# A change to a kernel

A Trainium2 kernel in raw Bass. Each change is traced through the code before it is run; then its result is given, and at the end why.

## The inputs

From the reference program:

~~~python
kernel_name = 'mk_seq_preln_d1_jaxref_r8_72e79f'
~~~

The reference program's inputs, by name, type and shape:

~~~text
L0_attn_x: float32 [2, 1024, 128]
L0_attn_W_attn: float32 [128, 384]
L0_attn_b_attn: float32 [384]
L0_attn_W_proj: float32 [128, 128]
L0_attn_b_proj: float32 [128]
L0_ffn_Wg: float32 [8, 128]
L0_ffn_W1: float32 [8, 512, 128]
L0_ffn_b1: float32 [8, 512]
L0_ffn_Wo: float32 [128, 256]
L0_ffn_bo: float32 [128]
~~~

## The kernel

This version passes the check below. Parts that the changes do not touch are left out, as marked.

~~~python
import concourse.bass as bass
from concourse import mybir
from contextlib import ExitStack
F32 = mybir.dt.float32
F32R = mybir.dt.float32r
U32 = mybir.dt.uint32
ALU = mybir.AluOpType
ACT = mybir.ActivationFunctionType
AX = mybir.AxisListType
P = 128
B, T, C = 2, 1024, 128
H, DH = 16, 8
WIN, POOLED, LEVELS = 64, 8, 4
NB = T // WIN
GH = 4
NG = H // GH
UNITS = B * NG
LK = LEVELS * POOLED
TT = T // P
SLOTS = 3
HR = GH * DH
VC = HR + GH
SR = SLOTS * HR
E, HID = 8, 256
TOPK = 2
LN_EPS, GATE_EPS = 1e-5, 1e-9
QSCALE = 1.0 / float(DH) ** 0.5
PAD = WIN
C_IDENT = 0
C_BAND = C_IDENT + P
C_POOLW = C_BAND + WIN
C_DEN = C_POOLW + 1
C_IOTA = C_DEN + GH
C_SPREAD = C_IOTA + E
C_HEAD = C_SPREAD + P
C_COLS = C_HEAD + GH
def shape_constants(np):
    c = np.zeros((P, C_COLS), np.float32)
    c[:, C_IDENT:C_IDENT + P] = np.eye(P)
    key, qry = np.arange(P)[:, None], np.arange(WIN)[None, :]
    c[:, C_BAND:C_BAND + WIN] = np.where((key > qry) & (key <= qry + WIN), np.finfo(np.float32).max, 0.0)
    weight = POOLED * 2.0 ** ((np.arange(P) % LK) // POOLED)
    c[:, C_POOLW] = weight
    for j in range(GH):
        c[j * LK:(j + 1) * LK, C_DEN + j] = weight[:LK]
    c[:, C_IOTA:C_IOTA + E] = np.arange(E)
    c[0:H, C_SPREAD:C_SPREAD + C] = np.arange(C)[None, :] // DH == np.arange(H)[:, None]
    for r in range(SR + 2 * GH):
        c[r, C_HEAD + r % GH] = 1.0
    return c
def weights_by_input(np, inputs):
    def paired(w, bias):
        rows = np.array(w, np.float32)
        rows[C - 1] = bias
        last = np.array(np.broadcast_to(w[C - 1], w.shape), np.float32)
        last[C - 1] = 0.0
        return rows, last
    def by_row(w):
        w = np.array(w, np.float32)
        for t in range(2):
            part = w[..., t * C:(t + 1) * C]
            part[...] = part.reshape(part.shape[:-1] + (NG, GH, DH)).swapaxes(-1, -2).reshape(part.shape).copy()
        return w
    wqkv, wqkv_last = paired(by_row(inputs["L0_attn_W_attn"]), by_row(inputs["L0_attn_b_attn"]))
    w1, w1_last = paired(np.asarray(inputs["L0_ffn_W1"]).transpose(2, 0, 1).reshape(C, E * 2 * HID), np.asarray(inputs["L0_ffn_b1"]).reshape(-1))
    wg, wg_last = paired(np.asarray(inputs["L0_ffn_Wg"]).T, 0.0)
    wo = np.asarray(inputs["L0_ffn_Wo"]).T.reshape(2, P, C).transpose(1, 0, 2)
    return {
        "x": inputs["L0_attn_x"], "wqkv": np.stack([wqkv, wqkv_last], 1), "w_proj": inputs["L0_attn_W_proj"], "b_proj": inputs["L0_attn_b_proj"],
        "wg": np.stack([wg, wg_last], 1), "w1": np.stack([w1.reshape(C, E, 2 * HID), w1_last.reshape(C, E, 2 * HID)], 2), "wo": wo,
        "b_o": inputs["L0_ffn_bo"], "shape_constants": shape_constants(np),
    }
GENERAL = {"xT", "qk", "kp", "v", "pv", "guard", "shiftT", "spread", "proj", "x2T", "gatelog", "hidT", "y"}
ACT_LAST = {"v", "hidT"}
ACT_FIRST = {"xT", "qk", "kp", "x2T"}
LAG = 3
GUARD_AT = [2, 0, 0, 5, 3, 1, 0]
HEADS_AT = {(u, (5 if u == NG - 1 else 6) + j): [(u + 2, j)] for u in range(UNITS - 2) if u + 2 != NG for j in range(GH)}
HEADS_AT.update({(NG - 1, 0): [(NG, 0), (NG, 1)], (NG - 1, 1): [(NG, 2), (NG, 3)]})
HEADS_BY_DVE = [("heads", 0, 2), ("heads", 0, 3)]
SPU = 2 + NB // 2
def schedule():
# ... lines 83 to 87 left out
    def mask():
        s.append(("mask",) + unmasked.pop(0))
    def attend():
        u, k = local.pop(0)
        s.append(("out", u, k))
        if k % 4 == 1:
            s.extend(norms)
            norms.clear()
        if k % 4 == 3:
            norms.append(("values", u, k // 4))
        if k == NB // 2 - 1:
            norms.append(("norm", u))
# ... lines 100 to 113 left out
    for u in range(UNITS):
# ... lines 115 to 133 left out
        if u % NG == NG - 1:
            mask()
            while local:
                if len(local) == 1 and u == NG - 1:
                    s.append(("pv", 1))
                attend()
            if u == UNITS - 1:
                s += norms + [("gate", 0, 3)]
            norms.clear()
    beside = {
        (0, 4): [("rden", 1)], (1, 4): [("spread", 1, 0), ("spread", 1, 1)], (3, 1): [("proj", 1, 0)],
        (3, 3): [("stat2", 1, 0)], (3, 5): [("proj", 1, 1)], (4, 2): [("stat2", 1, 1)], (4, 6): [("apply2", 1, 0)],
        (4, 7): [("apply2", 1, 1)], (5, 2): [("x2T", 1, 0)], (5, 4): [("x2T", 1, 1)], (6, 0): [("gatelog", 1, 0)],
# ... lines 147 to 149 left out
    for t in range(B * TT):
        for e in range(E):
            s.append(("hidden", t, e))
            s += beside.get((t, e), [])
            if t and e == 5:
                s.append(("hidT", t - 1))
            if t and e == 7:
                s.append(("y", t - 1))
    return s + [("hidT", B * TT - 1), ("y", B * TT - 1)]
SCHEDULE = schedule()
GEN = [s for s in SCHEDULE if s[0] in GENERAL]
GEN_AT = {s: n for n, s in enumerate(GEN)}
GEN_BANKS = 3
SCORE_BANKS = 3
HID_BANKS = 5
P_RING = 5
SIG_RING, TMP_RING = 3, 5
LAST_BY_PE = 2
LAST_EXPERTS = [(B * TT - 1, e) for e in range(E - LAST_BY_PE, E)]
STAGES = 3
LN_TILES = TT // 2
def build(nc, x_d, wqkv_d, wproj_d, bproj_d, wg_d, w1_d, wo_d, bo_d, const_d, out_d):
    ctx = ExitStack()
    with ctx:
        def sb(name, shape, dt=F32):
            return ctx.enter_context(nc.sbuf_tensor(name, shape, dt))
        def sem(name):
            return ctx.enter_context(nc.semaphore(name))
        const = sb("const", [P, C_COLS])
        ident = const[:, C_IDENT:C_IDENT + P]
        band = const[:, C_BAND:C_BAND + WIN]
        xres = sb("xres", [P, B * TT, C])
        xnorm = sb("xnorm", [P, B * TT, C])
        attT = sb("attT", [P, T])
        denom = sb("denom", [P, T])
        wqkv = attT[:, 0:6 * C].rearrange("p (n c) -> p n c", n=2)
        wqkv_hi = sb("wqkv_hi", [P, 3 * C], F32R)
        wqkv_lo = sb("wqkv_lo", [P, 3 * C], F32R)
        dcomp = sb("dcomp", [P, P])
# ... lines 189 to 194 left out
        pool_sum = [sb(f"pool_sum{l}", [P, T // (POOLED << l)]) for l in range(LEVELS)]
        xpool = sb("xpool", [P, NB, LEVELS, POOLED])
        xpool_hi = sb("xpool_hi", [P, NB, LK], F32R)
        xpool_lo = sb("xpool_lo", [P, NB, LK], F32R)
        arena = sb("arena", [P, 4, T], F32R)
        q_hi, q_lo, k_hi, k_lo = (arena[:, n, :] for n in range(4))
        kpool_hi = sb("kpool_hi", [P, NB * LK], F32R)
        kpool_lo = sb("kpool_lo", [P, NB * LK], F32R)
        vwin = sb("vwin", [P, NB, C])
        vpool = sb("vpool", [P, NB, NG, VC])
        qst = [sb(f"qst{i}", [P, T], F32R) for i in range(2)]
        qmk = [sb(f"qmk{i}", [P, GH, T], F32R) for i in range(2)]
# ... lines 207 to 209 left out
        vaug = [sb(f"vaug{i}", [P, NB // 2, GH, VC]) for i in range(2)]
        work = sb("work", [P, P_RING * 512 + 2 * NB * WIN])
        prob = [work[:, i * 512:(i + 1) * 512].rearrange("p (c j q) -> p c j q", c=2, j=GH) for i in range(P_RING)]
        probp = [work[:, P_RING * 512 + i * T:P_RING * 512 + (i + 1) * T].rearrange("p (c q) -> p c q", q=WIN) for i in range(2)]
# ... lines 214 to 223 left out
        w1_stage = [sb("w1_stage", [P, 2, 2 * HID]), sb("w1_stage2", [P, 2, 2 * HID]), xnorm[:, 0:TT, :].rearrange("p (n t) c -> p n (t c)", n=2)]
        w1T_hi = qmk[0][:, :, :].rearrange("p a (b n) -> p (a b) n", b=2)
        w1T_lo = arena[:, :, :].rearrange("p a (b n) -> p (a b) n", b=2)
        woT = sb("woT", [P, 2, C])
# ... lines 228 to 230 left out
        x2T = [(xT_hi, xT_lo), (kst[0], kst[1])]
        glog = sb("glog", [P, TT, E])
        gtop = sb("gtop", [P, TT, 8])
        gidx = sb("gidx", [P, TT, 8], U32)
        gidx_f = sb("gidx_f", [P, TT, TOPK])
        gexp = sb("gexp", [P, TT, E])
        gsel = sb("gsel", [P, 2, TT, E])
        gsum = sb("gsum", [P, 4, TT])
        comb = sb("comb", [P, B * TT, E])
        csum = sb("csum", [P, B * TT])
        ring = [work[:, i * HID:(i + 1) * HID] for i in range(SIG_RING + TMP_RING + 4)]
        sig, gtmp = ring[0:SIG_RING], ring[SIG_RING:SIG_RING + TMP_RING]
        gacc = ring[SIG_RING + TMP_RING:SIG_RING + TMP_RING + 2]
        hidT = [r.rearrange("p (a q) -> p a q", a=2) for r in ring[SIG_RING + TMP_RING + 2:]]
        ybias = sb("ybias", [P, C])
        yout = [sb(f"yout{i}", [P, C]) for i in range(2)]
        bank = [ctx.enter_context(nc.psum_tensor(f"bank{i}", [P, 512], F32)) for i in range(8)]
        def gen_bank(step):
            return bank[5 + GEN_AT[step] % GEN_BANKS]
        x_in = [sem(f"x_in{b}") for b in range(3)]
        const_in, wqkv_in, late_in = sem("const_in"), sem("wqkv_in"), sem("late_in")
        w1_in = [sem(f"w1_in{i}") for i in range(STAGES)]
        mask_done = sem("mask_done")
        xt_ready = sem("xt_ready")
        den_in, rden_ready, rden_in = sem("den_in"), sem("rden_ready"), sem("rden_in")
        zero_ready = sem("zero_ready")
        ones_ready = sem("ones_ready")
        heads_ready = sem("heads_ready")
        wqkv_ready = sem("wqkv_ready")
        gen_full = sem("gen_full")
        gen_hi = sem("gen_hi")
        gen_dve = sem("gen_dve")
        gen_act = sem("gen_act")
        veps_ready, rstd_ready, nmr_ready = sem("veps_ready"), sem("rstd_ready"), sem("nmr_ready")
        xn_ready, ln2_ready = sem("xn_ready"), sem("ln2_ready")
        xb_ready = sem("xb_ready")
        pool_ready = sem("pool_ready")
        shift_ready = sem("shift_ready")
        qst_in = [sem(f"qst_in{i}") for i in range(2)]
        kst_in = [sem(f"kst_in{i}") for i in range(2)]
        qmk_in = [sem(f"qmk_in{i}") for i in range(2)]
        pv_act = sem("pv_act")
        pkm_ready = sem("pkm_ready")
        shift_in = [sem(f"shift_in{i}") for i in range(2)]
        pks_in = sem("pks_in")
        score_full, exp_done, out_done, norm_done, vaug_ready = (sem(n) for n in ("score_full", "exp_done", "out_done", "norm_done", "vaug_ready"))
        w1_whole, w1_high, w1_ready = sem("w1_whole"), sem("w1_high"), sem("w1_ready")
        wg_ready = sem("wg_ready")
        gsub_ready, gexp_ready = sem("gsub_ready"), sem("gexp_ready")
        hid_full, sig_done, hid_done, acc_done = (sem(n) for n in ("hid_full", "sig_done", "hid_done", "acc_done"))
        out_sent = [sem(f"out_sent{i}") for i in range(2)]
        dve_step, pool_step = sem("dve_step"), sem("pool_step")
        def wait_gen_done(eng, step):
            kind = step[0] in ACT_LAST
            n = sum((s[0] in ACT_LAST) == kind for s in GEN[:GEN_AT[step] + 1])
            eng.wait_ge(gen_act if kind else gen_dve, n)
        def wait_gen_full(eng, step):
            eng.wait_ge(gen_full, GEN_AT[step] + 1)
        def wait_gen_hi(eng, step):
            eng.wait_ge(gen_hi, sum(s[0] in ACT_FIRST for s in GEN[:GEN_AT[step] + 1]))
        def wait_unit_loads(eng, u, *sems):
            for pair, n in sems:
                eng.wait_ge(pair[u % 2], 16 * n * (u // 2 + 1))
        def pv_part(eng, bk, ci, j):
            src = slice(ci * LK, (ci + 1) * LK)
            out = vpool[j * LK:(j + 1) * LK, ci:NB:4, :, j * DH:(j + 1) * DH]
            val = bk[src, :].rearrange("p (c g x) -> p c g x", c=4, g=NG)[:, :, :, j * DH:(j + 1) * DH]
            weight = const[src, C_POOLW:C_POOLW + 1]
            if ci >= 2:
                return eng.activation(out, val, ACT.Copy, scale=weight)
            return eng.tensor_scalar(out, val, weight, None, ALU.mult)
        def head_columns(eng, u, j):
            eng.wait_ge(pks_in, 48 * (u + 1))
            if u >= 2:
                eng.wait_ge(score_full, (u - 2) * SPU + 2)
            out = pkm[u % 2][0:SR, :, j, :]
            src = pks[:, :].bitcast(F32).rearrange("p (c k) -> p c k", k=LK)
            mine = const[0:SR, C_HEAD + j:C_HEAD + j + 1]
            if ("heads", u, j) in HEADS_BY_DVE:
                eng.tensor_scalar(out, src, mine, None, ALU.mult).then_inc(pkm_ready, 1)
            else:
                eng.activation(out, src, ACT.Copy, scale=mine).then_inc(pkm_ready, 1)
        PV_PARTS = [(ci, j) for ci in range(2) for j in range(GH)]
        QST, KST, QMK, SHIFT = (qst_in, 3), (kst_in, 3), (qmk_in, 4), (shift_in, 2)
        block = ctx.enter_context(nc.Block())
        @block.sync
        def _(sp):
            xv = x_d.rearrange("b (t p) c -> b p t c", p=P)
            sp.dma_start(xres[:, 0:TT // 2, :], xv[0, :, 0:TT // 2, :]).then_inc(x_in[0], 16)
            sp.dma_start(xres[:, TT // 2:TT, :], xv[0, :, TT // 2:TT, :]).then_inc(x_in[1], 16)
            sp.dma_start(const[:, :], const_d).then_inc(const_in, 16)
            sp.dma_start(xres[:, TT:2 * TT, :], xv[1]).then_inc(x_in[2], 16)
            sp.dma_start(wproj[:, :], wproj_d).then_inc(late_in, 16)
# ... lines 324 to 327 left out
            def move(dst, src):
                return sp.dma_start(dst.bitcast(F32), src.bitcast(F32))
            def load_w1(n):
                sp.dma_start(w1_stage[n % STAGES][:, :, :], w1_d[:, n]).then_inc(w1_in[n % STAGES], 16)
            def load_queries(u):
                b, g, s = u // NG, u % NG, u % 2
                rows = slice(g * HR, (g + 1) * HR)
                wait_gen_done(sp, ("qk", b, 0, 1))
                if u >= 2:
                    sp.wait_ge(score_full, (u - 2) * SPU + 2)
                    wait_unit_loads(sp, u - 2, QMK)
                for n, src in enumerate((q_hi, q_hi, q_lo)):
                    move(qst[s][n * HR:(n + 1) * HR, :], src[rows, :]).then_inc(qst_in[s], 16)
            def load_pooled(u):
                b, g, s = u // NG, u % NG, u % 2
                rows = slice(g * HR, (g + 1) * HR)
                if u:
                    sp.wait_ge(pkm_ready, GH * u)
                wait_gen_done(sp, ("kp", b))
                for n, src in enumerate((kpool_hi, kpool_lo, kpool_hi)):
                    move(pks[n * HR:(n + 1) * HR, :], src[rows, :]).then_inc(pks_in, 16)
            def load_stacks(u):
                load_queries(u)
                load_pooled(u)
            def load_keys(u):
                g, s = u % NG, u % 2
                rows = slice(g * HR, (g + 1) * HR)
                wait_gen_done(sp, ("qk", u // NG, 1, 1))
                if u >= 2:
                    sp.wait_ge(score_full, (u - 1) * SPU)
                for n, src in enumerate((k_hi, k_lo, k_hi)):
                    move(kst[s][n * HR:(n + 1) * HR, PAD:], src[rows, :]).then_inc(kst_in[s], 16)
            def load_head_queries(u):
                s = u % 2
                wait_unit_loads(sp, u, QST)
                if u < 2:
                    sp.wait_ge(zero_ready, 2 * u + 2)
                for j in range(GH):
                    move(qmk[s][j:SR:GH, j, :], qst[s][j:SR:GH, :]).then_inc(qmk_in[s], 16)
            def load_local(u):
                load_keys(u)
                load_head_queries(u)
            def load_shift(u):
                s = u % 2
                wait_gen_done(sp, ("shiftT", u))
                move(qmk[s][SR:SR + 2, :, :], nshiftT[:, :]).then_inc(shift_in[s], 16)
                move(qst[s][SR:SR + 2 * GH, :], nshiftT[:, :]).then_inc(shift_in[s], 16)
            def load_denominators(b):
                sp.wait_ge(norm_done, NG * (b + 1))
                for g in range(NG):
                    sp.dma_start(dcomp[g * HR:(g + 1) * HR, :], denom[g * HR:g * HR + GH, :]).then_inc(den_in, 16)
            def load_reciprocals(b):
                sp.wait_ge(rden_ready, b + 1)
                sp.dma_start(rden, dcomp[:, :]).then_inc(rden_in, 16)
# ... lines 382 to 420 left out
        def _(gp):
            steps = [0]
            def then(ins):
                steps[0] += 1
                ins.then_inc(pool_step, 1)
                gp.wait_ge(pool_step, steps[0])
            then(gp.memset(nhalf[:, :], -0.5))
            def rstd_of(n):
                cols = slice(LN_TILES * (n % 2), LN_TILES * (n % 2 + 1))
                gp.wait_ge(veps_ready, n + 1)
                gp.tensor_tensor(rstd[:, cols], veps[:, cols], nhalf[:, cols], ALU.pow).then_inc(rstd_ready, 1)
                if n >= 2 * B:
                    gp.wait_ge(rstd_ready, n + 1)
                    then(gp.tensor_tensor(nmr[:, cols], mv[:, cols, 0], rstd[:, cols], ALU.mult))
                    gp.tensor_scalar(nmr[:, cols], nmr[:, cols], -1.0, None, ALU.mult).then_inc(nmr_ready, 1)
            def add_bproj(b):
                gp.wait_ge(xn_ready, 2 * (b + 1))
                gp.wait_ge(late_in, 80)
                gp.tensor_tensor(xres[:, b * TT:(b + 1) * TT, :], xres[:, b * TT:(b + 1) * TT, :],
                                 bproj_b[:, :].unsqueeze(1).broadcast_to([P, TT, C]), ALU.add).then_inc(xb_ready, 1)
            def values_of(hu):
                u, h = hu // 2, hu % 2
                b, g = u // NG, u % NG
# ... lines 444 to 446 left out
                if hu >= 2:
                    gp.wait_ge(out_done, 4 * (hu - 1))
                half = NB // 2
                for j in range(GH):
# ... lines 451 to 453 left out
            def blank_keys(i):
                then(gp.memset(kst[i][:, 0:PAD].bitcast(F32), 0.0))
                gp.memset(kst[i][SR:SR + 2, :].bitcast(F32), 1.0).then_inc(zero_ready, 1)
                gp.wait_ge(zero_ready, 2 * i + 1)
            def blank_queries(i):
                gp.memset(qmk[i][:, :, :].bitcast(F32), 0.0).then_inc(zero_ready, 1)
                gp.wait_ge(zero_ready, 2 * i + 2)
            gp.memset(xnorm[:, :, C - 1:C], 1.0).then_inc(ones_ready, 1)
# ... lines 462 to 478 left out
            def whole_w1(n):
                st = w1_stage[n % STAGES]
                gp.wait_ge(w1_in[n % STAGES], 16 * (n // STAGES + 1))
                gp.tensor_tensor(st[:, 0, :], st[:, 0, :], st[:, 1, :], ALU.subtract).then_inc(w1_whole, 1)
# ... lines 483 to 506 left out
        def _(act):
# ... lines 508 to 514 left out
            for step in SCHEDULE:
# ... lines 516 to 536 left out
                elif kind == "v":
                    _, b, n = step
                    wait_gen_full(act, step)
                    if b:
                        act.wait_ge(vaug_ready, UNITS)
                    full = gen_bank(step)[:, :].rearrange("p (w c) -> p w c", w=4)
                    act.activation(vwin[:, 8 * n + 1:8 * n + 8:2, :], full, ACT.Copy)
                    act.activation(vwin[WIN:P, 8 * n:8 * n + 7:2, :], full[0:WIN], ACT.Copy)
                    k = 4 if n == 0 else 3
                    act.activation(vwin[0:WIN, 8 * n + 2:8 * n + 2 * k + 1:2, :], full[WIN:P, 0:k, :], ACT.Copy).then_inc(gen_act, 1)
                elif kind == "w1":
                    n = step[1]
# ... lines 549 to 572 left out
                elif kind == "score":
                    _, u, i = step
                    act.wait_ge(score_full, sc + 1)
                    if i < 2:
                        if u >= 2:
                            act.wait_ge(out_done, 8 * (u - 1))
                        act.activation(probp[u % 2][:, 8 * i:8 * (i + 1), :],
                                       bank[sc % SCORE_BANKS][:, :].rearrange("p (c q) -> p c q", q=WIN), ACT.Exp).then_inc(exp_done, 1)
                    else:
                        if lo >= P_RING:
                            act.wait_ge(out_done, lo - P_RING + 1)
                        act.activation(prob[lo % P_RING][:, :, :, :],
                                       bank[sc % SCORE_BANKS][:, :].rearrange("p (c j q) -> p c j q", c=2, j=GH), ACT.Exp).then_inc(exp_done, 1)
                        lo += 1
                    sc += 1
                elif kind == "norm":
# ... lines 589 to 594 left out
                    for e in range(2):
                        blocks = ob[:, :].rearrange("p (k q) -> p k q", q=WIN)
                        act.activation(by_parity[0][g * HR:(g + 1) * HR, :, e, :], blocks[64 * e:64 * e + HR], ACT.Copy)
                        ins = act.activation(by_parity[1][g * HR:g * HR + GH, :, e, :], blocks[64 * e + HR:64 * e + VC], ACT.Copy)
                    ins.then_inc(norm_done, 1)
                elif kind == "gate" and step[2] == 0:
                    act.wait_ge(gsub_ready, step[1] + 1)
                    act.activation(gexp[:, :, :], gexp[:, :, :], ACT.Exp).then_inc(gexp_ready, 1)
                elif kind == "hidden":
                    act.wait_ge(hid_full, hn + 1)
                    if hn == 0:
                        act.wait_ge(out_done, 8 * UNITS)
                    if hn >= SIG_RING:
                        act.wait_ge(hid_done, hn - SIG_RING + 1)
                    act.activation(sig[hn % SIG_RING][:, :], bank[hn % HID_BANKS][:, HID:2 * HID], ACT.Sigmoid).then_inc(sig_done, 1)
                    hn += 1
                elif kind == "hidT":
# ... lines 612 to 618 left out
        def _(dve):
            steps = [0]
            def then(ins):
                steps[0] += 1
                ins.then_inc(dve_step, 1)
                dve.wait_ge(dve_step, steps[0])
            def statistics(tiles):
                done = lns[0] - 1
                if done > 0:
                    dve.wait_ge(xn_ready, min(done, 2 * B))
                if done > 2 * B:
                    dve.wait_ge(ln2_ready, done - 2 * B)
                o = LN_TILES * (lns[0] % 2)
                for i, t in enumerate(tiles):
# ... lines 633 to 639 left out
            def normalise(tiles):
                o = LN_TILES * (lns[1] % 2)
                lns[1] += 1
                dve.wait_ge(rstd_ready, lns[1])
                for i, t in enumerate(tiles):
                    ins = dve.tensor_scalar(xnorm[:, t, 0:C - 1], xres[:, t, 0:C - 1], mv[:, o + i, 0:1], rstd[:, o + i:o + i + 1], ALU.subtract, ALU.mult)
                return ins
            def tiles_of(b, n):
                return range(b * TT + 4 * n, b * TT + 4 * n + 4)
            lns = [0, 0]
            def weights():
                dve.wait_ge(wqkv_in, 16)
                then(dve.tensor_tensor(wqkv[:, 0, :], wqkv[:, 0, :], wqkv[:, 1, :], ALU.subtract))
                then(dve.tensor_copy(wqkv_hi[:, :], wqkv[:, 0, :]))
                dve.tensor_tensor(wqkv_lo[:, :], wqkv[:, 0, :], wqkv_hi[:, :].bitcast(F32), ALU.subtract).then_inc(wqkv_ready, 1)
            def weight_columns():
                then(dve.tensor_copy(vpool[:, :, :, HR:VC].rearrange("p c g d -> p (c g) d"),
                                     const[:, C_DEN:C_DEN + GH].unsqueeze(1).broadcast_to([P, NB * NG, GH])))
            def gate(b, part):
                tiles = slice(b * TT, (b + 1) * TT)
                if part == 0:
                    wait_gen_done(dve, ("gatelog", b, 3))
                    for t in range(TT):
                        ins = dve.max(gtop[:, t, :], glog[:, t, :])
                    then(ins)
                    dve.tensor_tensor(gexp[:, :, :], glog[:, :, :], gtop[:, :, 0:1].broadcast_to([P, TT, E]), ALU.subtract).then_inc(gsub_ready, 1)
                if part == 1:
                    for t in range(TT):
                        ins = dve.max_index(gidx[:, t, :], gtop[:, t, :], glog[:, t, :])
                    then(ins)
                    then(dve.tensor_copy(gidx_f[:, :, :], gidx[:, :, 0:TOPK]))
                    for k in range(TOPK):
                        ins = dve.tensor_tensor(gsel[:, k, :, :], gidx_f[:, :, k:k + 1].broadcast_to([P, TT, E]),
                                                const[:, C_IOTA:C_IOTA + E].unsqueeze(1).broadcast_to([P, TT, E]), ALU.is_equal)
                    then(ins)
                if part == 2:
                    dve.wait_ge(gexp_ready, b + 1)
                    then(dve.tensor_reduce(gsum[:, 0, :], gexp[:, :, :], AX.X, ALU.add))
                    then(dve.reciprocal(gsum[:, 1, :], gsum[:, 0, :]))
                    dve.tensor_tensor(gexp[:, :, :], gexp[:, :, :], gsum[:, 1, :].unsqueeze(2).broadcast_to([P, TT, E]), ALU.mult)
                    then(dve.tensor_tensor(gsel[:, 0, :, :], gsel[:, 0, :, :], gsel[:, 1, :, :], ALU.add))
                    then(dve.tensor_tensor(gexp[:, :, :], gexp[:, :, :], gsel[:, 0, :, :], ALU.mult))
                if part == 3:
                    then(dve.tensor_reduce(gsum[:, 2, :], gexp[:, :, :], AX.X, ALU.add))
                    then(dve.tensor_scalar(gsum[:, 2, :], gsum[:, 2, :], GATE_EPS, None, ALU.add))
                    then(dve.reciprocal(gsum[:, 3, :], gsum[:, 2, :]))
                    then(dve.tensor_tensor(comb[:, tiles, :], gexp[:, :, :], gsum[:, 3, :].unsqueeze(2).broadcast_to([P, TT, E]), ALU.mult))
                    then(dve.tensor_reduce(csum[:, tiles], comb[:, tiles, :], AX.X, ALU.add))
            dve.memset(xT_hi[:, 0:PAD].bitcast(F32), 0.0)
            dve.memset(xT_lo[:, 0:PAD].bitcast(F32), 0.0)
            dve.memset(vpool[:, :, :, 0:HR].rearrange("p c g d -> p (c g) d"), 0.0)
            then(dve.memset(xpool[:, :, :, :], 0.0))
            hn = lo = 0
            for step in SCHEDULE:
                kind = step[0]
                if kind in GENERAL and kind not in ACT_LAST:
                    bk = gen_bank(step)
                    (wait_gen_hi if kind in ACT_FIRST else wait_gen_full)(dve, step)
                if kind == "weights":
                    weights()
                elif kind == "weight columns":
                    weight_columns()
                elif kind == "stat":
                    _, b, n = step
                    dve.wait_ge(x_in[n if b == 0 else 2], 16)
                    statistics(tiles_of(b, n))
                elif kind == "apply":
                    normalise(tiles_of(*step[1:])).then_inc(xn_ready, 1)
                elif kind == "xT":
                    _, b, n = step
                    if b:
# ... lines 711 to 715 left out
                elif kind == "pool":
                    wait_gen_done(dve, ("xT", step[1], 1))
                    for l in range(1, LEVELS):
                        pair = pool_sum[l - 1][:, :].rearrange("p (a two) -> p a two", two=2)
# ... lines 720 to 738 left out
                elif kind == "pv":
# ... lines 740 to 745 left out
                    pv_part(dve, bk, *PV_PARTS[-1]).then_inc(gen_dve, 1)
                elif kind == "guard":
                    _, u, m = step
                    if u and m == 0:
                        dve.wait_ge(shift_ready, u)
                    sc = bk[:, :].rearrange("p (i c j l k) -> p i c j l k", i=2, c=2, l=LEVELS, k=POOLED)
# ... lines 752 to 754 left out
                    mx = lmax[:, 2 * m:2 * m + 2, :, 0]
                    dve.tensor_reduce(mx[0:WIN, :, :], sc[0:WIN, :, 0, :, 0, :], AX.X, ALU.max)
                    dve.tensor_reduce(mx[WIN:P, :, :], sc[WIN:P, :, 1, :, 0, :], AX.X, ALU.max).then_inc(gen_dve, 1)
                elif kind == "shift":
                    u = step[1]
                    wait_gen_done(dve, ("guard", u, 3))
                    if u:
                        wait_gen_full(dve, ("shiftT", u - 1))
                    then(dve.tensor_reduce(nshift[:, :, :].rearrange("p j i -> p i j"), lmax[:, :, :, :], AX.X, ALU.min, negate=True))
                    then(dve.tensor_copy(nshift_parts[:, 0, :, :], nshift[:, :, :]))
                    dve.tensor_tensor(nshift_parts[:, 1, :, :], nshift[:, :, :], nshift_parts[:, 0, :, :].bitcast(F32), ALU.subtract)\
                       .then_inc(shift_ready, 1)
                elif kind == "shiftT":
                    u = step[1]
                    if u:
                        wait_unit_loads(dve, u - 1, SHIFT)
                    dve.tensor_copy(nshiftT[:, :], bk[0:2 * GH * TT, 0:P]).then_inc(gen_dve, 1)
                elif step in HEADS_BY_DVE:
                    head_columns(dve, *step[1:])
                elif kind == "mask":
                    _, u, k = step
                    dve.wait_ge(exp_done, u * SPU + 2 + k + 1)
                    dve.tensor_tensor(prob[lo % P_RING][:, :, :, :].rearrange("p c j q -> p (c j) q"),
                                      prob[lo % P_RING][:, :, :, :].rearrange("p c j q -> p (c j) q"),
                                      band.unsqueeze(1).broadcast_to([P, 2 * GH, WIN]), ALU.min).then_inc(mask_done, 1)
                    lo += 1
                elif kind == "rden":
                    dve.wait_ge(den_in, 16 * NG * (step[1] + 1))
                    dve.reciprocal(dcomp[:, :], dcomp[:, :]).then_inc(rden_ready, 1)
                elif kind == "spread":
                    _, b, h = step
                    cols = slice(512 * h, 512 * (h + 1))
                    dve.wait_ge(norm_done, NG * (b + 1))
                    dve.tensor_tensor(attT[:, cols], attT[:, cols], bk[:, :], ALU.mult).then_inc(gen_dve, 1)
                elif kind == "proj":
                    _, b, n = step
                    tiles = slice(b * TT + 4 * n, b * TT + 4 * n + 4)
                    dve.wait_ge(xb_ready, b + 1)
                    dve.tensor_tensor(xres[:, tiles, :], xres[:, tiles, :], bk[:, :].rearrange("p (t c) -> p t c", t=4), ALU.add)\
                       .then_inc(gen_dve, 1)
# ... lines 795 to 798 left out
                elif kind == "w1":
                    n = step[1]
                    if n == 0:
                        wait_unit_loads(dve, UNITS - 1, QST, KST)
                        wait_unit_loads(dve, UNITS - 2, QST, KST)
                    dve.wait_ge(w1_high, n + 1)
                    dve.tensor_tensor(w1T_lo[:, n, :], w1_stage[n % STAGES][:, 0, :], w1T_hi[:, n, :].bitcast(F32), ALU.subtract).then_inc(w1_ready, 1)
# ... lines 806 to 819 left out
                elif kind == "hidden":
                    _, t, e = step
                    dve.wait_ge(sig_done, hn + 1)
                    if e == 0:
                        if t >= 2:
                            wait_gen_full(dve, ("hidT", t - 2))
                        dst = gacc[t % 2]
                    else:
                        m = t * (E - 1) + e - 1
                        if m >= TMP_RING:
                            dve.wait_ge(acc_done, m - TMP_RING + 1)
                        dst = gtmp[m % TMP_RING]
                    dve.scalar_tensor_tensor(dst[:, :], bank[hn % HID_BANKS][:, 0:HID], comb[:, t, e:e + 1], sig[hn % SIG_RING][:, :],
                                             ALU.mult, ALU.mult).then_inc(hid_done, 1)
                    hn += 1
                elif kind == "y":
                    t = step[1]
                    if t >= 2:
                        dve.wait_ge(out_sent[t % 2], 16 * (t // 2))
                    if t:
                        wait_gen_done(dve, ("y", t - 1))
                    then(dve.scalar_tensor_tensor(ybias[:, :], bo_b[:, :], csum[:, t:t + 1], xres[:, t, :], ALU.mult, ALU.add))
                    dve.tensor_tensor(yout[t % 2][:, :], ybias[:, :], bk[:, 0:C], ALU.add).then_inc(gen_dve, 1)
        @block.tensor
        def _(pe):
            def split3(out, lhs, rhs, start=True, stop=True):
                pe.matmul(out, lhs[0], rhs[0], start=start, stop=False)
                pe.matmul(out, lhs[0], rhs[1], start=False, stop=False)
                return pe.matmul(out, lhs[1], rhs[0], start=False, stop=stop)
            wq, wk, wv = (tuple(w[:, t * C:(t + 1) * C] for w in (wqkv_hi, wqkv_lo)) for t in range(3))
            sc = lo = hn = 0
            for step in SCHEDULE:
                kind = step[0]
                if kind in GENERAL:
                    bk = gen_bank(step)
                    n = GEN_AT[step]
                    if n >= GEN_BANKS:
                        wait_gen_done(pe, GEN[n - GEN_BANKS])
                if kind == "xT":
                    _, b, n = step
                    pe.wait_ge(xn_ready, 2 * b + n + 1)
                    if b == n == 0:
                        pe.wait_ge(const_in, 16)
                        pe.wait_ge(ones_ready, 1)
                    for i in range(4):
                        ins = pe.transpose(bk[:, i * P:(i + 1) * P], xnorm[:, b * TT + 4 * n + i, :], ident)
                elif kind == "qk":
                    _, b, t, n = step
                    pe.wait_ge(wqkv_ready, 1)
                    pe.wait_ge(xt_ready, 2 * b + n + 1)
                    cols = slice(PAD + 512 * n, PAD + 512 * (n + 1))
                    ins = split3(bk[:, :], (wq, wk)[t], (xT_hi[:, cols], xT_lo[:, cols]))
                elif kind == "kp":
                    pe.wait_ge(pool_ready, step[1] + 1)
                    ins = split3(bk[:, :], wk, tuple(x[:, :, :].rearrange("p c k -> p (c k)") for x in (xpool_hi, xpool_lo)))
# ... lines 875 to 901 left out
                elif kind == "proj":
                    _, b, n = step
                    wait_gen_done(pe, ("spread", b, n))
                    pe.wait_ge(late_in, 80)
                    for i in range(4):
# ... lines 907 to 920 left out
                elif kind == "hidT":
# ... lines 922 to 926 left out
                    else:
                        pe.wait_ge(hid_done, E * B * TT)
                        rest = [gtmp[(t * (E - 1) + e - 1) % TMP_RING] for _, e in LAST_EXPERTS]
                        for i in range(2):
                            for k, src in enumerate(rest):
                                ins = pe.matmul(bk[:, i * P:(i + 1) * P], src[:, i * P:(i + 1) * P], ident, start=(i == k == 0), stop=False)
                        pe.wait_ge(acc_done, (E - 1) * (t + 1) - LAST_BY_PE)
                        for i in range(2):
                            ins = pe.matmul(bk[:, i * P:(i + 1) * P], gacc[t % 2][:, i * P:(i + 1) * P], ident, start=False, stop=(i == 1))
                elif kind == "y":
                    t = step[1]
# ... lines 938 to 942 left out
                elif kind == "score":
                    _, u, i = step
                    s = u % 2
                    out = bank[sc % SCORE_BANKS]
                    if sc >= SCORE_BANKS:
                        pe.wait_ge(exp_done, sc - SCORE_BANKS + 1)
                    if i == 0:
                        pe.wait_ge(heads_ready, min(u, 1) + 1)
                        wait_unit_loads(pe, u, SHIFT)
                    if i < 2:
                        for k in range(8):
                            c = 8 * i + k
                            ins = pe.matmul(out[:, k * WIN:(k + 1) * WIN], pkm[s][0:SR + 2 * GH, c, :, :].rearrange("p j k -> p (j k)"),
                                            qst[s][0:SR + 2 * GH, c * WIN:(c + 1) * WIN], start=True, stop=True)
                    else:
                        if i == 2:
                            wait_unit_loads(pe, u, KST, QMK)
                        for k in range(2):
                            c = 2 * (i - 2) + k
                            ins = pe.matmul(out[:, k * 256:(k + 1) * 256], kst[s][0:SR + 2, c * WIN:c * WIN + P],
                                            qmk[s][0:SR + 2, :, c * WIN:(c + 1) * WIN], start=True, stop=True)
                    ins.then_inc(score_full, 1)
                    sc += 1
                elif kind == "out":
                    _, u, k = step
                    hu = 2 * u + k // 4
                    ob = bank[3 + u % 2]
                    pe.wait_ge(mask_done, lo + 1)
                    if k % 4 == 0:
                        pe.wait_ge(vaug_ready, hu + 1)
                    if k == 0 and u >= 2:
                        pe.wait_ge(norm_done, u - 1)
                    if k == 0 and u % NG == 0:
                        wait_gen_done(pe, ("pv", u // NG))
                    o = [ob[64 * e:64 * e + VC, k * WIN:(k + 1) * WIN] for e in range(2)]
                    for j in range(GH):
                        for e in range(2):
                            pe.matmul(o[e], vaug[hu % 2][:, (2 * k + e) % 8, j, :], prob[lo % P_RING][:, e, j, :], start=(j == 0), stop=False)
                    for e in range(2):
                        c = 2 * k + e
                        ins = pe.matmul(o[e], vpool[:, c, u % NG, :], probp[u % 2][:, c, :], start=False, stop=True)
                    ins.then_inc(out_done, 1)
                    lo += 1
                elif kind == "hidden":
                    _, t, e = step
                    b = t // TT
                    if hn >= HID_BANKS:
                        pe.wait_ge(hid_done, hn - HID_BANKS + 1)
                    elif hn == 0:
                        pe.wait_ge(exp_done, UNITS * SPU)
                    elif hn == SCORE_BANKS:
                        pe.wait_ge(norm_done, UNITS)
                    if hn == 0:
                        pe.wait_ge(w1_ready, E)
                    if e == 0 and t % TT == 0:
                        wait_gen_done(pe, ("x2T", b, 1))
                    rows = slice(PAD + (t % TT) * P, PAD + (t % TT + 1) * P)
                    ins = split3(bank[hn % HID_BANKS][:, :], tuple(x[:, rows] for x in x2T[b]), (w1T_hi[:, e, :], w1T_lo[:, e, :]))
                    ins.then_inc(hid_full, 1)
                    hn += 1
                if kind in GENERAL:
                    ins.then_inc(gen_full, 1)
def kernel(**inputs):
    import numpy as np
    import concourse.bacc as bacc
    from concourse.bass_utils import run_bass_kernel_spmd
    nc = bacc.Bacc("TRN2", target_bir_lowering=False, num_devices=1)
    arrays, args = {}, []
    for name, a in weights_by_input(np, inputs).items():
        arrays[name] = np.ascontiguousarray(a)
        args.append(nc.dram_tensor(name, arrays[name].shape, mybir.dt.from_np(arrays[name].dtype), kind="ExternalInput").ap())
    args.append(nc.dram_tensor("out", (B, T, C), F32, kind="ExternalOutput").ap())
# ... lines 1015 to 1018 left out
~~~

## The check

Each version is built for the chip and then run in the instruction-level simulator with its race detector on. The run must end, and the outputs must be finite and agree with the reference within bounds. A version can fail by a data race, a semaphore race, a deadlock, NaN or inf, wrong values, a read of memory that it has not written, or a refusal by the build. The simulator fills memory that was never written with NaN and refuses most reads of bytes that still belong to an earlier tile. The race detector takes semaphore waits and drains, with what follows from them, as order. Queue order serves between TensorE's matmuls and transposes, except in the row-tile case below; on another engine it does not order a compute instruction's write after an earlier compute instruction's read, whatever the distance. It also counts as data races, when nothing orders them, two engines on one PSUM bank and 32-partition quadrant, reads included; two matmuls from different row tiles of one tiling mode into one bank and quadrant; and two Pool instructions in which different Q7 cores both read or both write the same 16 partitions, the cores being counted from each operand's start partition. A wait on an engine's compute instruction covers its earlier compute instructions. Most reads of SBUF or PSUM bytes last written under another tensor's name are refused, padding included.

## Change 1, to the kernel above

~~~diff
--- before.py
+++ after.py
@@ -33,12 +33,14 @@
 C_IOTA = C_DEN + GH
 C_SPREAD = C_IOTA + E
 C_HEAD = C_SPREAD + P
-C_COLS = C_HEAD + GH
+C_BARRED = C_HEAD + GH
+C_COLS = C_BARRED + WIN
 def shape_constants(np):
     c = np.zeros((P, C_COLS), np.float32)
     c[:, C_IDENT:C_IDENT + P] = np.eye(P)
     key, qry = np.arange(P)[:, None], np.arange(WIN)[None, :]
     c[:, C_BAND:C_BAND + WIN] = np.where((key > qry) & (key <= qry + WIN), np.finfo(np.float32).max, 0.0)
+    c[:, C_BARRED:C_BARRED + WIN] = np.where((key > qry) & (key <= qry + WIN), 0.0, -2.0 ** 127)
     weight = POOLED * 2.0 ** ((np.arange(P) % LK) // POOLED)
     c[:, C_POOLW] = weight
     for j in range(GH):
@@ -167,6 +169,12 @@
 LAST_BY_PE = 2
 LAST_EXPERTS = [(B * TT - 1, e) for e in range(E - LAST_BY_PE, E)]
 STAGES = 3
+MASK_BY_PE = (1, 3, 5, 7)
+STILL = {("xT", 0, 0): 14, ("xT", 0, 1): 10, ("kp", 0): 8, ("guard", 0, 0): 10, ("shiftT", 0): 4, ("score", 0, 0): 6}
+STILL.update({("shiftT", u): 4 for u in range(1, UNITS)})
+STILL.update({("guard", u, 0): 2 for u in range(1, UNITS)})
+STILL.update({("score", u, 0): 2 for u in range(1, UNITS)})
+STILL[("spread", 0, 0)] = 4
 LN_TILES = TT // 2
 def build(nc, x_d, wqkv_d, wproj_d, bproj_d, wg_d, w1_d, wo_d, bo_d, const_d, out_d):
     ctx = ExitStack()
@@ -243,6 +251,9 @@
         gacc = ring[SIG_RING + TMP_RING:SIG_RING + TMP_RING + 2]
         hidT = [r.rearrange("p (a q) -> p a q", a=2) for r in ring[SIG_RING + TMP_RING + 2:]]
         ybias = sb("ybias", [P, C])
+        still = sb("still", [P, 512], F32R)
+        ident_r = sb("ident_r", [P, P], F32R)
+        bar = sb("bar", [P, WIN], F32R)[:, :]
         yout = [sb(f"yout{i}", [P, C]) for i in range(2)]
         bank = [ctx.enter_context(nc.psum_tensor(f"bank{i}", [P, 512], F32)) for i in range(8)]
         def gen_bank(step):
@@ -251,6 +262,7 @@
         const_in, wqkv_in, late_in = sem("const_in"), sem("wqkv_in"), sem("late_in")
         w1_in = [sem(f"w1_in{i}") for i in range(STAGES)]
         mask_done = sem("mask_done")
+        still_ready, bar_ready = sem("still_ready"), sem("bar_ready")
         xt_ready = sem("xt_ready")
         den_in, rden_ready, rden_in = sem("den_in"), sem("rden_ready"), sem("rden_in")
         zero_ready = sem("zero_ready")
@@ -284,6 +296,13 @@
             kind = step[0] in ACT_LAST
             n = sum((s[0] in ACT_LAST) == kind for s in GEN[:GEN_AT[step] + 1])
             eng.wait_ge(gen_act if kind else gen_dve, n)
+        def barred_by_pe(lo):
+            return lo % (NB // 2) in MASK_BY_PE
+        def wait_prob(eng, lo):
+            if barred_by_pe(lo):
+                eng.wait_ge(exp_done, lo // (NB // 2) * SPU + 2 + lo % (NB // 2) + 1)
+            else:
+                eng.wait_ge(mask_done, sum(not barred_by_pe(k) for k in range(lo + 1)))
         def wait_gen_full(eng, step):
             eng.wait_ge(gen_full, GEN_AT[step] + 1)
         def wait_gen_hi(eng, step):
@@ -653,6 +672,8 @@
                 then(dve.tensor_copy(wqkv_hi[:, :], wqkv[:, 0, :]))
                 dve.tensor_tensor(wqkv_lo[:, :], wqkv[:, 0, :], wqkv_hi[:, :].bitcast(F32), ALU.subtract).then_inc(wqkv_ready, 1)
             def weight_columns():
+                dve.tensor_copy(ident_r[:, :], ident)
+                dve.tensor_copy(bar, const[:, C_BARRED:C_BARRED + WIN]).then_inc(bar_ready, 1)
                 then(dve.tensor_copy(vpool[:, :, :, HR:VC].rearrange("p c g d -> p (c g) d"),
                                      const[:, C_DEN:C_DEN + GH].unsqueeze(1).broadcast_to([P, NB * NG, GH])))
             def gate(b, part):
@@ -685,6 +706,7 @@
                     then(dve.reciprocal(gsum[:, 3, :], gsum[:, 2, :]))
                     then(dve.tensor_tensor(comb[:, tiles, :], gexp[:, :, :], gsum[:, 3, :].unsqueeze(2).broadcast_to([P, TT, E]), ALU.mult))
                     then(dve.tensor_reduce(csum[:, tiles], comb[:, tiles, :], AX.X, ALU.add))
+            dve.memset(still[:, :].bitcast(F32), 0.0).then_inc(still_ready, 1)
             dve.memset(xT_hi[:, 0:PAD].bitcast(F32), 0.0)
             dve.memset(xT_lo[:, 0:PAD].bitcast(F32), 0.0)
             dve.memset(vpool[:, :, :, 0:HR].rearrange("p c g d -> p (c g) d"), 0.0)
@@ -773,10 +795,10 @@
                     head_columns(dve, *step[1:])
                 elif kind == "mask":
                     _, u, k = step
-                    dve.wait_ge(exp_done, u * SPU + 2 + k + 1)
-                    dve.tensor_tensor(prob[lo % P_RING][:, :, :, :].rearrange("p c j q -> p (c j) q"),
-                                      prob[lo % P_RING][:, :, :, :].rearrange("p c j q -> p (c j) q"),
-                                      band.unsqueeze(1).broadcast_to([P, 2 * GH, WIN]), ALU.min).then_inc(mask_done, 1)
+                    if not barred_by_pe(lo):
+                        dve.wait_ge(exp_done, u * SPU + 2 + k + 1)
+                        tile = prob[lo % P_RING][:, :, :, :].rearrange("p c j q -> p (c j) q")
+                        dve.tensor_tensor(tile, tile, band.unsqueeze(1).broadcast_to([P, 2 * GH, WIN]), ALU.min).then_inc(mask_done, 1)
                     lo += 1
                 elif kind == "rden":
                     dve.wait_ge(den_in, 16 * NG * (step[1] + 1))
@@ -847,9 +869,18 @@
                 pe.matmul(out, lhs[0], rhs[1], start=False, stop=False)
                 return pe.matmul(out, lhs[1], rhs[0], start=False, stop=stop)
             wq, wk, wv = (tuple(w[:, t * C:(t + 1) * C] for w in (wqkv_hi, wqkv_lo)) for t in range(3))
+            def keep_streaming(times, done):
+                u = done // (NB // 2)
+                if u >= 2:
+                    pe.wait_ge(norm_done, u - 1)
+                for _ in range(times):
+                    pe.matmul(bank[3 + u % 2][:, :], still[:, 0:P], still[:, :], start=(done % (NB // 2) == 0), stop=False, skip_group_check=True)
+            pe.wait_ge(still_ready, 1)
             sc = lo = hn = 0
             for step in SCHEDULE:
                 kind = step[0]
+                if step in STILL:
+                    keep_streaming(STILL[step], lo)
                 if kind in GENERAL:
                     bk = gen_bank(step)
                     n = GEN_AT[step]
@@ -957,30 +988,37 @@
                     else:
                         if i == 2:
                             wait_unit_loads(pe, u, KST, QMK)
+                        barred = barred_by_pe(i - 2)
+                        if barred:
+                            if u == 0:
+                                pe.wait_ge(bar_ready, 1)
+                            pe.matmul(out[:, :], ident_r[:, :], bar.unsqueeze(1).broadcast_to([P, 2 * GH, WIN]), start=True, stop=False)
                         for k in range(2):
                             c = 2 * (i - 2) + k
                             ins = pe.matmul(out[:, k * 256:(k + 1) * 256], kst[s][0:SR + 2, c * WIN:c * WIN + P],
-                                            qmk[s][0:SR + 2, :, c * WIN:(c + 1) * WIN], start=True, stop=True)
+                                            qmk[s][0:SR + 2, :, c * WIN:(c + 1) * WIN], start=not barred, stop=(k == 1 or not barred))
                     ins.then_inc(score_full, 1)
                     sc += 1
                 elif kind == "out":
                     _, u, k = step
                     hu = 2 * u + k // 4
                     ob = bank[3 + u % 2]
-                    pe.wait_ge(mask_done, lo + 1)
+                    wait_prob(pe, lo)
                     if k % 4 == 0:
                         pe.wait_ge(vaug_ready, hu + 1)
-                    if k == 0 and u >= 2:
-                        pe.wait_ge(norm_done, u - 1)
+                    if k == 0:
+                        keep_streaming(1, lo)
                     if k == 0 and u % NG == 0:
                         wait_gen_done(pe, ("pv", u // NG))
                     o = [ob[64 * e:64 * e + VC, k * WIN:(k + 1) * WIN] for e in range(2)]
                     for j in range(GH):
                         for e in range(2):
-                            pe.matmul(o[e], vaug[hu % 2][:, (2 * k + e) % 8, j, :], prob[lo % P_RING][:, e, j, :], start=(j == 0), stop=False)
+                            pe.matmul(o[e], vaug[hu % 2][:, (2 * k + e) % 8, j, :], prob[lo % P_RING][:, e, j, :], start=False, stop=False,
+                                      skip_group_check=True)
                     for e in range(2):
                         c = 2 * k + e
-                        ins = pe.matmul(o[e], vpool[:, c, u % NG, :], probp[u % 2][:, c, :], start=False, stop=True)
+                        ins = pe.matmul(o[e], vpool[:, c, u % NG, :], probp[u % 2][:, c, :], start=False, stop=True,
+                                        skip_group_check=True)
                     ins.then_inc(out_done, 1)
                     lo += 1
                 elif kind == "hidden":
~~~

### Trace

1. Hunks, in order.
- Constants: `C_BARRED` adds 64 columns to `const` (337 to 401), holding 0 in the band and -2^127 outside.
- Tables: `MASK_BY_PE = (1, 3, 5, 7)` and `STILL`, keyed by schedule steps.
- SBUF: `still` [P,512] F32R, `ident_r` [P,P] F32R, `bar` [P,64] F32R.
- Semaphores: `still_ready`, `bar_ready`.
- Helpers: `barred_by_pe`, `wait_prob`.
- DVE: `weight_columns` fills `ident_r` and `bar`; a memset fills `still`; the mask step skips barred tiles.
- PE: `keep_streaming` writes bank 3 or 4; barred scores get a bar matmul in banks 0-2; `out` uses `wait_prob`, a zeroing matmul, and `start=False` throughout.

2. Space and operands. Growth is 256 + 2048 + 512 + 256 = 3072 bytes per partition. The printed tensors, plus estimated sizes for `kst`, `pkm`, `pks` and `xT`, come to about 196 KB against 208 KiB usable. Some declarations are left out, so no exact total is formed, but the margin looks well above the growth. The bar matmul has lhsT [128,128] and rhs [128,8,64] with a step-0 middle dimension, giving 512 output columns: one full bank. A multi-dimensional moving operand against a 2-D output already occurs with `qmk[s][0:SR + 2, :, ...]`. Both operands are F32R, written by DVE copies with F32R outputs.

3. Who writes `still`? `dve.memset(still...).then_inc(still_ready, 1)` is the first printed memset of the DVE setup, and PE runs `pe.wait_ge(still_ready, 1)` before its loop. That closes it for all streaming matmuls.

4. Who writes `ident_r` and `bar`? Two DVE copies, the second with `.then_inc(bar_ready, 1)`. A wait on it covers the earlier `ident_r` copy. The first barred score is u=0, i=3, and there `if u == 0: pe.wait_ge(bar_ready, 1)` stands; later units follow on PE. Do these copies read `const` before its DMA lands? The next statement in `weight_columns` reads `const[:, C_DEN:...]` at the same point in the queue, so the new reads need the same event and precede it with no wait between; whatever orders that read sits before the function. Where the step "weight columns" stands in the schedule is left out. A cycle would need DVE steps before it to depend on PE work after score (0,3). Since `out` (0,0) relies on `pv` for vpool, the columns must be filled before that; nothing printed puts them late.

5. Bar values. Output row m gets bar[m, q], since identity terms off the diagonal give 0 or -0. In the band: 0 + score. Outside: -2^127 + score, which is finite, and Exp gives 0. -2^127 is a power of two and so survives F32R rounding. The former `min` with `band` gave 0 outside and the exponential inside: the same result. Layout: score columns are (c, j, q) with q innermost, 8 groups of 64, matching the broadcast.

6. Accumulation in score banks. The bar matmul has `start=True` and covers 128 partitions by 512 columns, setting every bit. k=0 then adds to columns 0-255 and k=1 to 256-511, both with `start=not barred` = False. The stop flag comes only with k=1. The Trainium skill's page on PSUM says a matmul without first_mm adds where the bit is set, so both halves add. The printed `hidT` branch closes two 128-column pieces of a bank in the same way, with one start and one stop. Reuse of the bank: `pe.wait_ge(exp_done, sc - SCORE_BANKS + 1)` is earlier in the step than the bar matmul, so ACT has finished reading.
Row tiles: K is 128 for the bar and SR+2 = 98 for the scores, both needing the whole four-strip height. No differing row tile arises.

7. Counts in `wait_prob`. SPU = 10. lo=0: mask_done >= 1. lo=1: exp_done >= 0+2+1+1 = 4, that is scores 0-3. lo=2: mask_done >= 2. lo=33 (u=4, k=1): exp_done >= 44. lo=62: mask_done >= 32. lo=63: exp_done >= 80. DVE increments for k = 0, 2, 4, 6 in each unit, 32 in all, and `lo += 1` stays outside its `if`. All agree. On the score side `barred_by_pe(i - 2)` gives the same k.
The barred tiles lose DVE between ACT and PE. Is `probp` still covered? Exp of scores 0 and 1 precedes on ACT, and the exp_done count includes it; the unbarred path goes exp_done, DVE, mask_done.

8. Ring reuse. ACT writes prob slot lo%5 after `out_done` >= lo-4. That `out` waited for the mask or exp of the old tile, so DVE's read and write are behind it. Barred slots are never touched by DVE.
Which later DVE work leaned on the removed waits? Unit 7 now ends at exp_done 79 on DVE instead of 80. `gacc` and `gtmp` alias `work`, but DVE waits `sig_done`, and ACT's first sigmoid waits `out_done, 8 * UNITS`. The arena overlay waits on QST and KST loads. `attT` in spread waits `norm_done`. These do not need the lost edge. The DVE part of `pv` is partly left out.

9. Zeroing of the out banks. out (0,0): `keep_streaming(1, 0)` has start=True into bank 3, all 128 partitions and 512 columns, writing zeros and setting bits. Then j=0..3 and the pooled term add onto zeros in ob[0:36] and ob[64:100], columns 0-63. For k=1, columns 64-127 are still zero with bits set. k=7 uses columns 448-511. Each unit is zeroed once more at k=0, as lo = 8u makes `done % 8 == 0`. A STILL call in mid-unit, say done=11, has start=False and adds zero to bank 4: partial sums are unchanged. A STILL call at done = 8u zeroes a bank whose unit has not begun. Could it erase a finished unit? done//8 has by then moved to the other bank.

10. Does streaming collide with ACT's norm read of the same bank? For done in 8u..8u+7, bank 3+u%2 was last read by norm(u-2), and `pe.wait_ge(norm_done, u - 1)` precedes the matmuls. norm(u) reads only after unit u's outs, and streaming has then left for the other bank. Units 0 and 1 have no earlier reader. ACT's `ins.then_inc(norm_done, 1)` is on the last activation and covers the former ones. The removed `if k == 0 and u >= 2` wait is reproduced inside the helper for the same count.

11. Can that wait, now possibly earlier, form a cycle? At done=16 it needs norm_done >= 1. `attend` flushes the norms after out (1,1), so norm(0) stands before lo=16 in the schedule. At done=24, norm(1) follows out (2,1). The same holds up to u=7, except norm(3), which the `norms.clear()` at u=NG-1 leaves to unprinted schedule lines; norm_done >= 4 is first asked at lo=40, a whole unit later. For this to hang, norm(3) would have to sit after a STILL step at lo=40, close to the old wait in out (5,0). Nothing printed shows this.

12. Flags. The zeroing group never stops before `out` adds to it; all matmuls in these banks carry `skip_group_check=True`. Hidden work on banks 3 and 4 begins at hn=3 after `norm_done, UNITS`, with its own start flag, and no STILL key belongs to that phase.

13. Weighing. No printed line yields a race, miscount or wrong value. Remaining doubt lies in the unseen positions of "weight columns" and norm(3), and in the unprinted space. The riskiest new access is the zero streaming into bank 3 or 4, closed by `pe.wait_ge(norm_done, u - 1)`. The forecast is that the version passes.

Verdict before the run: it passes the check (chance of passing: 85 in 100).

### Result

The version passed the check. It also gave the right result on a Trainium2 chip.

## Why change 1 passed

A near version produced NaN or inf:

~~~text
NonfiniteError: dcomp has 8192 nonfinite elements, 50%
~~~

From that version to this one:

~~~diff
--- before.py
+++ after.py
@@ -175,5 +175,5 @@
 STILL.update({("guard", u, 0): 2 for u in range(1, UNITS)})
 STILL.update({("score", u, 0): 2 for u in range(1, UNITS)})
-STILL.update({("spread", b, 0): 4 for b in range(B)})
+STILL[("spread", 0, 0)] = 4
 LN_TILES = TT // 2
 def build(nc, x_d, wqkv_d, wproj_d, bproj_d, wg_d, w1_d, wo_d, bo_d, const_d, out_d):
@@ -871,5 +871,5 @@
             wq, wk, wv = (tuple(w[:, t * C:(t + 1) * C] for w in (wqkv_hi, wqkv_lo)) for t in range(3))
             def keep_streaming(times, done):
-                u = min(done // (NB // 2), UNITS - 1)
+                u = done // (NB // 2)
                 if u >= 2:
                     pe.wait_ge(norm_done, u - 1)
@@ -1007,6 +1007,6 @@
                     if k % 4 == 0:
                         pe.wait_ge(vaug_ready, hu + 1)
-                    if k == 0 and u >= 2:
-                        pe.wait_ge(norm_done, u - 1)
+                    if k == 0:
+                        keep_streaming(1, lo)
                     if k == 0 and u % NG == 0:
                         wait_gen_done(pe, ("pv", u // NG))
@@ -1014,8 +1014,10 @@
                     for j in range(GH):
                         for e in range(2):
-                            pe.matmul(o[e], vaug[hu % 2][:, (2 * k + e) % 8, j, :], prob[lo % P_RING][:, e, j, :], start=(j == 0), stop=False)
+                            pe.matmul(o[e], vaug[hu % 2][:, (2 * k + e) % 8, j, :], prob[lo % P_RING][:, e, j, :], start=False, stop=False,
+                                      skip_group_check=True)
                     for e in range(2):
                         c = 2 * k + e
-                        ins = pe.matmul(o[e], vpool[:, c, u % NG, :], probp[u % 2][:, c, :], start=False, stop=True)
+                        ins = pe.matmul(o[e], vpool[:, c, u % NG, :], probp[u % 2][:, c, :], start=False, stop=True,
+                                        skip_group_check=True)
                     ins.then_inc(out_done, 1)
                     lo += 1
~~~

The fragile place is a bank of out sums left open while streaming matmuls run into it. A mid-unit `keep_streaming` has `start=(done % (NB // 2) == 0)` false and covers all 512 columns. The PSUM page of the Trainium skill gives the rule: without first_mm a matmul adds where the bit is set and overwrites where it is clear, and first_mm clears the bits of the whole bank on the quadrants written.

The near version had `start=(j == 0)` in every out step. Each k thus cleared the bits of the earlier k, whose sums stood in other 64-column pieces. The next streaming zeros then overwrote those sums instead of adding. The denominator rows, `blocks[64 * e + HR:64 * e + VC]`, became 0, passed through `denom` to `dcomp`, and `dve.reciprocal(dcomp[:, :], dcomp[:, :])` gave inf. That fits "dcomp has 8192 nonfinite elements, 50%" of 128 × 128. Which half is likely set by where the STILL steps fall in the partly left-out schedule.

Here `keep_streaming(1, lo)` at k == 0 zeroes the bank once with start true and sets every bit. The out matmuls then use `start=False`, so both products and later zeros only add. The score banks follow the same rule: the bar matmul covers 512 columns before both halves add.

The trace in hindsight. Step 9 decided it: the bank is zeroed once, bits stay set, and a STILL call at done=11 "adds zero to bank 4". It did not say what a start in each out step would do. Steps 6 and 7 close the score banks and counts; 44, 32 and 80 recount correctly. Two sentences of the trace are too wide, without harm to the verdict. Step 8's "Barred slots are never touched by DVE" holds only while a slot holds a barred tile: slot 0 serves tile 0, which DVE masks, and then tile 5, which is barred. Step 12's "all matmuls in these banks carry `skip_group_check=True`" holds for the streaming and out matmuls, but not for the hidden ones, which `split3` later issues into banks 3 and 4 without it. Step 2's total was an estimate, and steps 4 and 11 rested on left-out schedule lines; the pass settles that the build fits, the constants are filled in time and no cycle over norm(3) exists. The chip run gave the right result too.

To carry over. When zero-valued filler matmuls without start are put into a PSUM bank holding open sums, check that no later start in that bank and quadrant has cleared the bits of finished columns, since there the filler overwrites with zeros.
